# A change to a kernel

A Trainium2 kernel in Tile. Each change is traced through the code before it is run; then its result is given, and at the end why.

## The inputs

From the reference program:

~~~python
kernel_name = 'mk_xattn_seq_d1_seqx_r2_879c67'
_drawn_inputs = setup_inputs
def setup_inputs(seed: int=0):
    np.random.seed(seed)
    _w = jnp.asarray
    def _rec_inputs():
        import jax
        import jax.numpy as jnp
        _rk = jax.random.key(seed)
        x = 7.22e-05 + 1 * jax.random.normal(jax.random.fold_in(_rk, 1), (32, 256, 1024), jnp.float32)
        _lenS = 256 - jax.random.randint(jax.random.fold_in(_rk, 7), (32,), 0, max(1, 256 // 4) + 1, jnp.int32)
        _lenS2 = 256 - jax.random.randint(jax.random.fold_in(_rk, 8), (32,), 0, max(1, 256 // 4) + 1, jnp.int32)
        _ctx_2048P = jax.random.normal(jax.random.fold_in(_rk, 11), (32, 16, 1024), jnp.float32)
        _ctx_2048c = jax.random.dirichlet(jax.random.fold_in(_rk, 511), 0.3 * jnp.ones((16,), jnp.float32), (32, 256))
        _ctx_2048t = jnp.einsum('bsk,bkd->bsd', _ctx_2048c, _ctx_2048P)
        _ctx_2048t = _ctx_2048t * jax.lax.rsqrt(jnp.mean(jnp.square(_ctx_2048t)) + 1e-12) * 0.953939
        ctx_2048 = 4.13588e-05 + 0.999923 * (_ctx_2048t + 0.3 * jax.random.normal(jax.random.fold_in(_rk, 611), (32, 256, 1024), jnp.float32))
        return (x, ctx_2048)
    x, ctx_2048 = _rec_inputs()
    def _L0_xattn_setup():
        import jax, jax.numpy as jnp
        import numpy as np
        B, C, N = (8, 256, 1024)
        key = jax.random.key(seed)
        ks = jax.random.split(key, 7)
        s = 1.0 / np.sqrt(C)
        return {'x': jax.random.normal(ks[0], (B, C, N), dtype=jnp.float32), 'y': jax.random.normal(ks[1], (B, C, N), dtype=jnp.float32), 'w_qk': jax.random.normal(ks[2], (C, C), dtype=jnp.float32) * s, 'w_v': jax.random.normal(ks[3], (C, C), dtype=jnp.float32) * s, 'b_v': jax.random.normal(ks[4], (C,), dtype=jnp.float32) * s, 'w_t': jax.random.normal(ks[5], (C, C), dtype=jnp.float32) * s, 'b_t': jax.random.normal(ks[6], (C,), dtype=jnp.float32) * s}
    _L0_xattn_all = _L0_xattn_setup()
    _L0_xattn_in = {k: v for k, v in _L0_xattn_all.items() if k in ('w_qk', 'w_v', 'b_v', 'w_t', 'b_t')}
    del _L0_xattn_all
    return {'x': x, 'ctx_2048': ctx_2048, 'L0_xattn_w_qk': _L0_xattn_in['w_qk'], 'L0_xattn_w_v': _L0_xattn_in['w_v'], 'L0_xattn_b_v': _L0_xattn_in['b_v'], 'L0_xattn_w_t': _L0_xattn_in['w_t'], 'L0_xattn_b_t': _L0_xattn_in['b_t']}
def setup_inputs(seed=0):
    import zlib
    import numpy as np
    out = dict(_drawn_inputs(seed))
    spreads = {}
    factors = {}
    for name, (base, spread) in spreads.items():
        noise = np.random.default_rng([zlib.crc32(name.encode()), seed]).standard_normal(out[name].shape)
        drawn = base * np.exp(spread * noise) if base else spread * noise
        out[name] = jnp.asarray(drawn.astype(out[name].dtype))
    for name, factor in factors.items():
        out[name] = (out[name] * factor).astype(out[name].dtype)
    return out
~~~

## The kernel

This version passes the check below.

~~~python
from contextlib import ExitStack, nullcontext
import concourse.bass as bass
import concourse.tile as tile
from concourse import mybir
from concourse.bass import ts
from concourse.masks import make_identity
from concourse._compat import with_exitstack
F32 = mybir.dt.float32
AF = mybir.ActivationFunctionType
ALU = mybir.AluOpType
AX = mybir.AxisListType
@with_exitstack
def kernel_body(
    ctx: ExitStack,
    tc: tile.TileContext,
    x: bass.AP,
    y: bass.AP,
    w_qk: bass.AP,
    w_v: bass.AP,
    b_v: bass.AP,
    w_t: bass.AP,
    b_t: bass.AP,
    out: bass.AP,
):
    nc = tc.nc
    B, C, N = x.shape
    P = 128
    KC = C // P
    NT = N // P
    MB = 512
    MH = N // MB
    HT = NT // 2
    EPS = 1e-7
    G32 = 32
    NG = P // G32
    NB = N // G32
    BIG = 3.0e38
    const = ctx.enter_context(tc.tile_pool(name="const", bufs=1))
    xp = ctx.enter_context(tc.tile_pool(name="xp", bufs=2))
    yp = ctx.enter_context(tc.tile_pool(name="yp", bufs=1))
    ps_m = ctx.enter_context(tc.tile_pool(name="ps_m", bufs=8, space=bass.MemoryType.PSUM))
    class InOrder:
        def __init__(self, engine):
            self.engine = engine
            self.last = None
        def __getattr__(self, name):
            def call(*args, **kwargs):
                behind = nullcontext() if self.last is None else tc.issue_after(self.last.ins)
                with behind:
                    self.last = getattr(self.engine, name)(*args, **kwargs)
                return self.last
            return call
    pe, dve, act, pool = (InOrder(g) for g in (nc.tensor, nc.vector, nc.scalar, nc.gpsimd))
    def bank(name):
        return ps_m.tile([P, MB], F32, tag="m", name=name)
    loaded = {}
    def load(tag, b, pieces=1):
        from_, p = (x, xp) if tag == "x" else (y, yp)
        to = p.tile([P, KC, N], F32, tag=tag, name=f"{tag}_{b}")
        from_ = from_[b].rearrange("(k p) n -> p k n", p=P)
        W = KC // pieces
        for j in range(pieces):
            nc.sync.dma_start(to[:, ts(j, W)], from_[:, ts(j, W)])
        loaded[tag, b] = to
    def quarters(from_):
        return from_.rearrange("(k p) (h n) -> p k h n", p=P, h=MH)
    def corners(from_):
        q = quarters(from_)[:, 0, 0, :]
        return bass.AP(
            tensor=q.tensor, offset=q.offset, ap=[q.ap[0], [P * N + MB, 2], q.ap[-1]]
        )
    def accumulate(into, from_):
        return pool.dma_start(into, from_, accum_op=ALU.add)
    ep = ctx.enter_context(tc.tile_pool(name="ep", bufs=1))
    scratch = ep.tile([P, 3, HT, MB], F32, tag="et", name="scratch").rearrange(
        "p j t m -> p (j t) m"
    )
    def room(j):
        return scratch[:, j, : KC * C].rearrange("p (k c) -> p k c", k=KC)
    wqk, wv, wt = room(0), room(1), room(2)
    ident = scratch[:, 3, :P]
    bv = scratch[:, 4, :KC].rearrange("p (k o) -> p k o", o=1)
    bt = const.tile([P, KC, 1], F32, name="bt")
    nbt = const.tile([P, KC, 1], F32, name="nbt")
    uc = const.tile([P, 1, C], F32, name="uc")
    nc.sync.dma_start(wqk, w_qk.rearrange("(k p) c -> p k c", p=P))
    load("x", 0, KC)
    nc.sync.dma_start(wt, w_t.rearrange("(k p) c -> p k c", p=P))
    nc.sync.dma_start(bv, b_v.rearrange("(k p o) -> p k o", p=P, o=1))
    nc.sync.dma_start(wv, w_v.rearrange("(k p) c -> p k c", p=P))
    nc.sync.dma_start(bt, b_t.rearrange("(k p o) -> p k o", p=P, o=1))
    load("y", 0)
    zeros = const.tile([P, MB], F32, name="zeros")
    few = const.tile([P, P], F32, name="few")
    dve.memset(few, 0.0)
    dve.memset(zeros, 0.0)
    parts = const.tile([P, NB, NG + 1], F32, name="parts")
    dve.memset(parts[:, :, NG], EPS)
    idle = bank("idle")
    for _ in range(8):
        pe.matmul(idle[:, :P], few, few, start=True, stop=True)
    make_identity(nc, ident)
    def lefts(name, ps, sign=1.0):
        w = const.tile([P, KC, C], F32, name=name)
        for k in range(KC):
            act.mul(w[:, k, :], ps[k][:, :C], sign)
        sums = const.tile([P, 4, P], F32, name=f"{name}s")
        s1, s2, s3, s4 = (sums[:, j] for j in range(4))
        def stt(out_, block, factor, other, op):
            dve.scalar_tensor_tensor(out_, block, factor * sign, other, ALU.mult, op)
        p11, p12, p21 = ps[0][:, :P], ps[1][:, :P], ps[0][:, P:C]
        a11, a12, a21, a22 = w[:, 0, :P], w[:, 1, :P], w[:, 0, P:], w[:, 1, P:]
        stt(s1, p21, 1.0, a22, ALU.subtract)
        stt(s3, p11, 1.0, a21, ALU.subtract)
        stt(s2, p11, -1.0, s1, ALU.add)
        stt(s4, p12, 1.0, s2, ALU.add)
        return w, (a11, a12, s4, a22, s1, s2, s3)
    pg = [bank(f"pg_{i}") for i in range(KC)]
    for i in range(KC):
        for k in range(KC):
            pe.matmul(
                pg[i][:, :C], wqk[:, k, ts(i, P)], wqk[:, k, :], start=(k == 0), stop=(k == KC - 1)
            )
    _, g_left = lefts("g", pg, -1.0)
    def turned_weights():
        pt = [bank(f"pt_{i}") for i in range(KC)]
        for i in range(KC):
            for k in range(KC):
                pe.transpose(pt[i][:, ts(k, P)], wt[:, k, ts(i, P)], ident)
        return lefts("wtT", pt)
    def value_weights(wtT):
        pw = [bank(f"pw_{i}") for i in range(KC)]
        for i in range(KC):
            for k in range(KC):
                pe.matmul(
                    pw[i][:, :C], wv[:, k, ts(i, P)], wtT[:, k, :], start=(k == 0), stop=(k == KC - 1)
                )
        return lefts("wvtT", pw, -1.0)[1]
    bvb = scratch[:, 6, : KC * P].rearrange("p (k c) -> p k c", k=KC)
    def spread_bias():
        for k in range(KC):
            act.activation(bvb[:, k, :], few, AF.Identity, bias=bv[:, k, :], scale=1.0)
    def value_bias(wtT):
        pb = bank("pb")
        for k in range(KC):
            pe.matmul(
                pb[:, :C], bvb[:, k, :], wtT[:, k, :], start=(k == 0), stop=(k == KC - 1)
            )
        act.mul(uc[:, 0, :], pb[:, :C], -1.0)
        act.mul(nbt[:, :, 0], bt[:, :, 0], -1.0)
    up = ctx.enter_context(tc.tile_pool(name="up", bufs=2))
    one = ctx.enter_context(tc.tile_pool(name="one", bufs=1))
    cp = ctx.enter_context(tc.tile_pool(name="cp", bufs=2))
    sp = ctx.enter_context(tc.tile_pool(name="sp", bufs=4))
    def temp(tag, name):
        return cp.tile([P, MB], F32, tag=tag, name=name)
    def matmul(into, lhs, rhs, onto=False):
        pe.matmul(into, lhs, rhs, start=not onto, stop=True, skip_group_check=onto)
    def summed(tag, b):
        p = up if tag == "x" else one
        s = p.tile([P, 4, MB], F32, tag=f"{tag}s", name=f"{tag}s_{b}")
        t1, t3, t4, t2 = (s[:, j] for j in range(4))
        to = loaded[tag, b]
        b11, b12 = to[:, 0, ts(0, MB)], to[:, 0, ts(1, MB)]
        b21, b22 = to[:, 1, ts(0, MB)], to[:, 1, ts(1, MB)]
        if b == 0:
            pool.tensor_tensor(t1, b11, b12, ALU.add)
            pool.tensor_tensor(t2, b22, t1, ALU.add)
            pool.tensor_tensor(t3, b12, b22, ALU.add)
            pool.tensor_tensor(t4, b21, t2, ALU.add)
            steps = []
        else:
            from_ = (x if tag == "x" else y)[b]
            q = quarters(from_)
            nc.sync.dma_start(s[:, :2], q[:, 0, 1:2, :].to_broadcast([P, 2, MB]))
            nc.sync.dma_start(s[:, 2:], q[:, 1])
            steps = [
                lambda: accumulate(s[:, :2], corners(from_)),
                lambda: accumulate(s[:, 2:], s[:, 0:1].to_broadcast([P, 2, MB])),
                lambda: accumulate(t4, q[:, 1, 1]),
            ]
        return (b11, b21, b22, t4, t1, t2, t3), steps
    class Seven:
        def __init__(self, name, b):
            self.name = name
            self.b = b
        def bank(self, j):
            return bank(f"p{self.name}{j}_{self.b}")
        def kept(self, p, tag):
            s = temp(tag, f"{self.name}{tag}_{self.b}")
            act.copy(s, p)
            return s
        def p1(self):
            self.one = self.bank(1)
            self.product(self.one, 1)
            self.p1s = self.kept(self.one, "p1s")
        def p5(self):
            self.two = self.bank(5)
            self.product(self.two, 5)
            self.p5s = self.kept(self.two, "p5s")
        def p2(self):
            self.three = self.bank(2)
            self.product(self.three, 2)
        def p6(self):
            self.product(self.one, 6, True)
            self.w = self.kept(self.one, "w")
        def p3(self):
            self.product(self.two, 3, True)
        def p7(self):
            self.product(self.one, 7, True)
        def p4(self):
            self.product(self.one, 4, True)
        def c11(self):
            self.combine(0, 0, self.three, self.p1s, ALU.add)
        def c12(self):
            self.combine(0, 1, self.two, self.w, ALU.subtract)
        def c22(self):
            self.combine(1, 1, self.p5s, self.one, ALU.subtract)
    class Keys(Seven):
        def __init__(self, b, xr):
            super().__init__("g", b)
            self.xr = xr
            self.gx = one.tile([P, KC, N], F32, tag="gx", name=f"gx_{b}")
        def product(self, into, j, onto=False):
            matmul(into, g_left[j - 1], self.xr[j - 1], onto)
        def block(self, i, h):
            return self.gx[:, i, ts(h, MB)]
        def combine(self, i, h, in0, in1, op):
            dve.tensor_tensor(self.block(i, h), in0, in1, op)
        def c21(self):
            act.copy(self.block(1, 0), self.one)
        def factors(self):
            a11, a12, a21, a22 = (self.block(i, h) for h, i in ((0, 0), (0, 1), (1, 0), (1, 1)))
            gt = one.tile([P, 4, MB], F32, tag="gt", name=f"gt_{self.b}")
            s1, s2, s3, s4 = (gt[:, j] for j in range(4))
            pool.tensor_tensor(s1, a21, a22, ALU.subtract)
            pool.tensor_tensor(s2, s1, a11, ALU.subtract)
            steps = [
                lambda: pool.tensor_tensor(s4, s2, a12, ALU.add),
                lambda: pool.tensor_tensor(s3, a11, a21, ALU.subtract),
            ]
            return (a11, a12, s4, a22, s1, s2, s3), steps
    class Values(Seven):
        def __init__(self, b, xr):
            super().__init__("u", b)
            self.xr = xr
            self.ut = up.tile([P, NT, C], F32, tag="ut", name=f"ut_{b}")
        def product(self, into, j, onto=False):
            for t in range(HT):
                pe.matmul(
                    into[:, ts(t, P)],
                    self.xr[j - 1][:, ts(t, P)],
                    u_left[j - 1],
                    start=(t == 0 and not onto),
                    stop=(t == HT - 1),
                    skip_group_check=True,
                )
        def tiles(self, p):
            return p.rearrange("p (t c) -> p t c", t=HT)
        def block(self, i, h):
            return self.ut[:, h * HT : h * HT + HT, ts(i, P)]
        def combine(self, i, h, in0, in1, op):
            dve.tensor_tensor(self.block(i, h), self.tiles(in0), self.tiles(in1), op)
        def c21(self):
            act.copy(self.block(1, 0), self.tiles(self.one))
        def bias(self):
            accumulate(self.ut, uc.to_broadcast([P, NT, C]))
        def factors(self):
            us = up.tile([P, 4, HT, P], F32, tag="us", name=f"us_{self.b}")
            s1, s2, s3, s4 = (us[:, j] for j in range(4))
            a11, a12, a21, a22 = (self.block(i, h) for i in range(2) for h in range(2))
            steps = [
                lambda: pool.tensor_tensor(s1, a21, a22, ALU.add),
                lambda: pool.tensor_tensor(s2, s1, a11, ALU.subtract),
                lambda: pool.tensor_tensor(s3, a11, a21, ALU.subtract),
                lambda: pool.tensor_tensor(s4, a12, s2, ALU.subtract),
            ]
            return (a11, a12, s4, a22, s1, s2, s3), steps
    class Energy(Seven):
        def __init__(self, b, t, lhs, rhs):
            super().__init__("e", f"{b}_{t}")
            self.t = t
            self.lhs, self.rhs = lhs, rhs
            self.ends = {}
        def product(self, into, j, onto=False):
            matmul(into, self.rhs[j - 1][:, ts(self.t, P)], self.lhs[j - 1], onto)
        def combine(self, i, h, in0, in1, op):
            n = h * HT + self.t
            nm = sp.tile([P, 1], F32, tag=f"nm{i}", name=f"nm_{self.b}_{h}_{i}")
            dve.tensor_tensor_reduce(
                out=e[:, n, ts(i, MB)],
                in0=in0 if h == 0 else in1,
                in1=in1 if h == 0 else in0,
                scale=1.0,
                scalar=self.ends.get(h, BIG if h == 0 else -BIG),
                op0=op,
                op1=ALU.min if h == 0 else ALU.max,
                accum_out=nm,
            )
            if (i, h) == (1, 1):
                bias = sp.tile([P, 1], F32, tag="bias", name=f"bias_{self.b}")
                dve.tensor_scalar(bias, nm, -1.0, None, ALU.mult)
                nm = bias
            self.ends[h] = nm
        def c21(self):
            self.combine(1, 0, self.one, zeros, ALU.add)
        def exp(self, h):
            n = h * HT + self.t
            rs = sp.tile([P, 1], F32, tag="rs", name=f"rs_{self.b}_{h}")
            act.activation(
                e[:, n, :], e[:, n, :], AF.Exp, bias=self.ends[h], scale=2.0 * h - 1.0, accum_out=rs
            )
            self.rs = rs
        def scale(self, h):
            n = h * HT + self.t
            ri = sp.tile([P, 1], F32, tag=f"ri{n}", name=f"ri_{self.b}_{h}")
            dve.reciprocal(ri, self.rs)
            scales[n] = ri
        def share(self, h):
            n = h * HT + self.t
            self.scale(h)
            dve.scalar_tensor_tensor(acc, e[:, n, :], scales[n], acc, ALU.mult, ALU.add)
    class Attention(Seven):
        def __init__(self, b, xr, ur):
            super().__init__("o", b)
            self.xr, self.ur = xr, ur
            self.left = []
            et = ep.tile([P, 3, HT, MB], F32, tag="et", name=f"et_{b}")
            self.b11, self.b12 = e[:, :HT, ts(0, MB)], e[:, :HT, ts(1, MB)]
            self.b21, self.b22 = e[:, HT:, ts(0, MB)], e[:, HT:, ts(1, MB)]
            self.t1, self.t2, self.t4 = (et[:, j] for j in range(3))
            self.t3 = self.t1
            self.er = self.b11, self.b21, self.b22, self.t4, self.t1, self.t2, self.t3
        def normal(self, half, h, part=None):
            tiles = range(half * HT, half * HT + HT)
            for n in tiles if part is None else tiles[2 * part : 2 * part + 2]:
                cols = e[:, n, ts(h, MB)]
                dve.scalar_tensor_tensor(
                    cols, cols, scales[n], rc[:, ts(h, MB)], ALU.mult, ALU.mult
                )
        def mix(self, out_, in0, in1, op, part=None):
            for j in range(HT // 2) if part is None else (part,):
                two = ts(j, 2)
                dve.tensor_tensor(out_[:, two], in0[:, two], in1[:, two], op)
        def xpart(self, into, j, onto=False):
            pe.matmul(
                into, t_left[j - 1], self.xr[j - 1], start=not onto, stop=False, skip_group_check=True
            )
        def epart(self, into, j, tiles=range(HT)):
            for t in tiles:
                pe.matmul(
                    into,
                    self.ur[j - 1][:, t],
                    self.er[j - 1][:, t],
                    start=False,
                    stop=(t == HT - 1),
                    skip_group_check=True,
                )
        def biased(self, p, tag, bias):
            s = temp(tag, f"o{tag}_{self.b}")
            act.activation(s, p, AF.Identity, bias=bias, scale=1.0)
            return s
        def store(self, i, h, ot):
            nc.sync.dma_start(out[self.b, ts(i, P), ts(h, MB)], ot)
        def combine(self, i, h, in0, in1, op):
            z = temp("z", f"z_{self.b}_{i}_{h}")
            dve.tensor_tensor(z, in0, in1, op)
            self.left.append((i, h, z))
        def put(self):
            i, h, z = self.left.pop(0)
            xt = loaded["x", self.b]
            dve.scalar_tensor_tensor(z, z, 0.0, xt[:, i, ts(h, MB)], ALU.max, ALU.add)
            self.store(i, h, z)
        def c21(self):
            z = temp("z", f"z_{self.b}_1_0")
            act.activation(z, self.one, AF.Relu, bias=bt[:, 1, :], scale=1.0)
            dve.tensor_tensor(z, z, loaded["x", self.b][:, 1, ts(0, MB)], ALU.add)
            self.store(1, 0, z)
        def begin(self):
            self.one, self.two, self.three = self.bank(1), self.bank(5), self.bank(2)
            self.xpart(self.one, 1)
            self.xpart(self.two, 5)
            self.xpart(self.three, 2)
        def run(self, u, before=None):
            self.normal(0, 0)
            self.normal(1, 0)
            for j in range(HT // 2):
                self.normal(0, 1, j)
                self.mix(self.t1, self.b11, self.b12, ALU.add, j)
            if u:
                u.c22()
            if before:
                before.put()
                before.c21()
            self.normal(1, 1)
            self.mix(self.t2, self.t1, self.b22, ALU.subtract)
            self.epart(self.one, 1)
            self.p1s = self.biased(self.one, "p1s", bt[:, 0, :])
            self.epart(self.three, 2)
            self.epart(self.two, 5)
            self.p5s = self.biased(self.two, "p5s", bt[:, 1, :])
            self.xpart(self.one, 6, True)
            if u:
                u.p4()
                u.c21()
                u.c11()
                u.c12()
            self.c11()
            self.put()
            self.xpart(self.two, 3, True)
            self.epart(self.two, 3, (0, 1))
            self.epart(self.one, 6)
            self.w = self.biased(self.one, "w", nbt[:, 0, :])
            self.mix(self.t3, self.b12, self.b22, ALU.subtract)
            self.mix(self.t4, self.b21, self.t2, ALU.subtract)
            self.epart(self.two, 3, (2,))
            if u:
                self.epart(self.two, 3, (3,))
                self.c12()
        def end(self):
            self.xpart(self.one, 4, True)
            self.epart(self.one, 4)
        def finish(self):
            xb = temp("op1s", f"xb_{self.b}")
            act.activation(
                xb, loaded["x", self.b][:, 1, ts(0, MB)], AF.Identity, bias=bt[:, 1, :], scale=1.0
            )
            self.xpart(self.one, 7, True)
            self.epart(self.one, 7)
            self.epart(self.two, 3, (3,))
            self.c22()
            self.put()
            self.c12()
            self.put()
            self.end()
            z = temp("z", f"z_{self.b}_1_0")
            dve.scalar_tensor_tensor(z, self.one, nbt[:, 1, :], xb, ALU.max, ALU.add)
            self.store(1, 0, z)
    def columns(b):
        dve.tensor_reduce(
            parts[:, :, 0],
            acc.rearrange("p (j r) -> p j r", r=G32),
            AX.X,
            ALU.add,
            apply_transpose=True,
        )
    def moved(out_, in_):
        dve.tensor_reduce(out_, in_.unsqueeze(2), AX.X, ALU.add)
    def inverse(b):
        sc = one.tile([P, NB, 1], F32, tag="sc", name=f"sc_{b}")
        s = sc[:, :, 0]
        for a in range(1, NG):
            moved(parts[:G32, :, a], parts[ts(a, G32), :, 0])
        dve.tensor_reduce(s[:G32], parts[:G32], AX.X, ALU.add)
        dve.reciprocal(s[:G32], s[:G32])
        moved(s[G32 : 2 * G32], s[:G32])
        moved(s[2 * G32 :], s[: 2 * G32])
        rc = one.tile([P, NB, G32], F32, tag="rc", name=f"rc_{b}")
        dve.transpose(rc.rearrange("p j r -> p (j r)"), sc.to_broadcast([P, NB, G32]))
        return rc.rearrange("p j r -> p (j r)")
    scales = {}
    load("x", 1)
    xr, _ = summed("x", 0)
    g = Keys(0, xr)
    g.p1()
    g.p5()
    g.p2()
    g.c11()
    g.p6()
    wtT, t_left = turned_weights()
    spread_bias()
    g.p3()
    g.c12()
    g.p7()
    g.c22()
    u_left = value_weights(wtT)
    g.p4()
    g.c21()
    rhs, _ = summed("y", 0)
    lhs, gsteps = g.factors()
    for step in gsteps:
        step()
    gsteps = []
    xn, xsteps = summed("x", 1)
    xsteps[0]()
    u = Values(0, xr)
    u.p1()
    u.p5()
    value_bias(wtT)
    u.p2()
    u.c11()
    u.p6()
    u.p3()
    u.c12()
    u.p7()
    u.c22()
    before = None
    for b in range(B):
        more = b + 1 < B
        pair = []
        for t in range(HT):
            now = Energy(b, t, lhs, rhs)
            pair.append(now)
            now.p1()
            if t > 0:
                pair[t - 1].exp(1)
            now.p5()
            if t == 0:
                if b == 0:
                    u.p4()
                    u.c21()
                    u.bias()
                    xsteps[1]()
                    xsteps[2]()
                elif more:
                    before.end()
                    before.c21()
                    load("x", b + 1)
                e = ep.tile([P, NT, N], F32, tag="e", name=f"e_{b}")
                acc = one.tile([P, N], F32, tag="acc", name=f"acc_{b}")
                ur, usteps = u.factors()
                for step in usteps[:1] + gsteps + usteps[1:]:
                    step()
            if t > 1:
                pair[t - 2].share(0)
            if t == 0:
                now.p6()
            now.p2()
            now.c11()
            if t == 1:
                pair[0].scale(1)
            if t > 1:
                pair[t - 1].share(1)
            if t > 0:
                now.p6()
            if t == 1:
                act.activation(acc, e[:, HT, :], AF.Copy, scale=scales[HT])
            if t > 0:
                pair[t - 1].p4()
                pair[t - 1].c21()
                pair[t - 1].exp(0)
            now.p3()
            now.c12()
            now.p7()
            now.c22()
            if more and b > 0:
                if t == 0:
                    xn, xsteps = summed("x", b + 1)
                else:
                    xsteps[t - 1]()
        last = pair[-1]
        if more:
            g = Keys(b + 1, xn)
            g.p1()
        last.exp(1)
        if more:
            g.p5()
        else:
            before.xpart(before.one, 7, True)
        pair[2].share(0)
        last.p4()
        last.c21()
        last.share(1)
        if more:
            load("y", b + 1)
            rhs, ysteps = summed("y", b + 1)
            g.p6()
        else:
            before.epart(before.one, 7)
        last.exp(0)
        if more:
            g.p2()
            g.c11()
            g.p3()
        else:
            now = Attention(b, xr, ur)
            now.begin()
        last.share(0)
        columns(b)
        if more:
            g.p7()
            g.c12()
            g.c22()
            un = Values(b + 1, xn)
            un.p1()
            un.p5()
            un.p2()
            un.p6()
        else:
            before.c22()
        rc = inverse(b)
        if more:
            un.p3()
            g.p4()
            g.c21()
            un.p7()
            lhs, gsteps = g.factors()
        if more:
            now = Attention(b, xr, ur)
            now.begin()
            ysteps[0]()
            now.run(un)
            if b + 2 < B:
                now.xpart(now.one, 7, True)
                now.epart(now.one, 7)
                now.c22()
                now.put()
            now.put()
            ysteps[1]()
            un.bias()
            ysteps[2]()
            before = now
            xr, u = xn, un
        else:
            before.end()
            now.run(None, before)
            now.finish()
_INS = [
    "x", "ctx_2048", "L0_xattn_w_qk", "L0_xattn_w_v", "L0_xattn_b_v", "L0_xattn_w_t", "L0_xattn_b_t",
]
_OUTS = [((32, 256, 1024), "float32")]
def kernel(**inputs):
    import numpy as _np
    import concourse.bacc as _bacc
    import concourse.tile as _tile
    from concourse import mybir as _mybir
    from concourse.bass_utils import run_bass_kernel_spmd as _run
    nc = _bacc.Bacc("TRN2", target_bir_lowering=False, num_devices=1)
    arrays, args = {}, []
    for name in _INS:
        a = _np.ascontiguousarray(inputs[name])
        arrays[f"in_{name}_dram"] = a
        args.append(nc.dram_tensor(f"in_{name}_dram", a.shape, _mybir.dt.from_np(a.dtype), kind="ExternalInput").ap())
    for i, (shape, dtype) in enumerate(_OUTS):
        dt = _mybir.dt.from_np(_np.dtype(dtype))
        args.append(nc.dram_tensor(f"out_{i}_dram", shape, dt, kind="ExternalOutput").ap())
    with _tile.TileContext(nc) as tc:
        kernel_body(tc, *args)
    r = _run(nc, [arrays], core_ids=[0])
    got = tuple(r.results[0][f"out_{i}_dram"] for i in range(len(_OUTS)))
    return got[0]
~~~

## The check

Each version is built for the chip and then run in the instruction-level simulator with its race detector on. The run must end, and the outputs must be finite and agree with the reference within bounds. A version can fail by a data race, a semaphore race, a deadlock, NaN or inf, wrong values, a read of memory that it has not written, or a refusal by the build. The simulator fills memory that was never written with NaN and refuses most reads of bytes that still belong to an earlier tile. Tile gives a tile its slot at its first write; tiles of one tag take their slots in the order in which the code first writes them, while other ready work may be reordered; a deadlock over slots is found when the kernel is built.

## Change 1, to the kernel above

~~~diff
--- before.py
+++ after.py
@@ -82,7 +82,8 @@
     bv = scratch[:, 4, :KC].rearrange("p (k o) -> p k o", o=1)
     bt = const.tile([P, KC, 1], F32, name="bt")
     nbt = const.tile([P, KC, 1], F32, name="nbt")
-    uc = const.tile([P, 1, C], F32, name="uc")
+    bu = const.tile([P, KC, 1], F32, name="bu")
+    nbu = const.tile([P, KC, 1], F32, name="nbu")
     nc.sync.dma_start(wqk, w_qk.rearrange("(k p) c -> p k c", p=P))
     load("x", 0, KC)
     nc.sync.dma_start(wt, w_t.rearrange("(k p) c -> p k c", p=P))
@@ -94,6 +95,7 @@
     few = const.tile([P, P], F32, name="few")
     dve.memset(few, 0.0)
     dve.memset(zeros, 0.0)
+    behind = const.tile([P, 1], F32, name="behind")
     parts = const.tile([P, NB, NG + 1], F32, name="parts")
     dve.memset(parts[:, :, NG], EPS)
     idle = bank("idle")
@@ -136,17 +138,19 @@
                     pw[i][:, :C], wv[:, k, ts(i, P)], wtT[:, k, :], start=(k == 0), stop=(k == KC - 1)
                 )
         return lefts("wvtT", pw, -1.0)[1]
-    bvb = scratch[:, 6, : KC * P].rearrange("p (k c) -> p k c", k=KC)
-    def spread_bias():
-        for k in range(KC):
-            act.activation(bvb[:, k, :], few, AF.Identity, bias=bv[:, k, :], scale=1.0)
     def value_bias(wtT):
         pb = bank("pb")
-        for k in range(KC):
-            pe.matmul(
-                pb[:, :C], bvb[:, k, :], wtT[:, k, :], start=(k == 0), stop=(k == KC - 1)
-            )
-        act.mul(uc[:, 0, :], pb[:, :C], -1.0)
+        for i in range(KC):
+            for k in range(KC):
+                pe.matmul(
+                    pb[:, i : i + 1],
+                    wtT[:, k, ts(i, P)],
+                    bv[:, k, :],
+                    start=(k == 0),
+                    stop=(k == KC - 1),
+                )
+        act.mul(nbu[:, :, 0], pb[:, :KC], 1.0)
+        act.mul(bu[:, :, 0], pb[:, :KC], -1.0)
         act.mul(nbt[:, :, 0], bt[:, :, 0], -1.0)
     up = ctx.enter_context(tc.tile_pool(name="up", bufs=2))
     one = ctx.enter_context(tc.tile_pool(name="one", bufs=1))
@@ -244,29 +248,35 @@
         def __init__(self, b, xr):
             super().__init__("u", b)
             self.xr = xr
-            self.ut = up.tile([P, NT, C], F32, tag="ut", name=f"ut_{b}")
+            self.ut = up.tile([P, KC, MH, MB], F32, tag="ut", name=f"ut_{b}")
         def product(self, into, j, onto=False):
-            for t in range(HT):
-                pe.matmul(
-                    into[:, ts(t, P)],
-                    self.xr[j - 1][:, ts(t, P)],
-                    u_left[j - 1],
-                    start=(t == 0 and not onto),
-                    stop=(t == HT - 1),
-                    skip_group_check=True,
-                )
-        def tiles(self, p):
-            return p.rearrange("p (t c) -> p t c", t=HT)
+            matmul(into, u_left[j - 1], self.xr[j - 1], onto)
+        def bias(self, tag):
+            return {"p1s": bu[:, 0, :], "w": nbu[:, 0, :], "p5s": bu[:, 1, :]}[tag]
+        def kept(self, p, tag):
+            s = temp(tag, f"u{tag}_{self.b}")
+            act.activation(s, p, AF.Identity, bias=self.bias(tag), scale=1.0)
+            return s
         def block(self, i, h):
-            return self.ut[:, h * HT : h * HT + HT, ts(i, P)]
+            return self.ut[:, i, h]
         def combine(self, i, h, in0, in1, op):
-            dve.tensor_tensor(self.block(i, h), self.tiles(in0), self.tiles(in1), op)
+            dve.tensor_tensor(self.block(i, h), in0, in1, op)
         def c21(self):
-            act.copy(self.block(1, 0), self.tiles(self.one))
-        def bias(self):
-            accumulate(self.ut, uc.to_broadcast([P, NT, C]))
+            act.activation(self.block(1, 0), self.one, AF.Identity, bias=bu[:, 1, :], scale=1.0)
+        def turn(self):
+            turned = one.tile([P, KC * MH, NG, P], F32, tag="turned", name=f"turned_{self.b}")
+            for i in range(KC):
+                for h in range(MH):
+                    dve.transpose(
+                        turned[:, i * MH + h].rearrange("p g (c t) -> p g t c", t=HT),
+                        self.block(i, h).rearrange("p (g k t) -> p g t k", g=NG, t=HT),
+                    )
+            to = self.ut.rearrange("p i h (a c) -> p (i h) a c", a=NG)
+            for a in range(NG):
+                for g in range(NG):
+                    nc.sync.dma_start(to[ts(g, G32), :, a, :], turned[ts(a, G32), :, g, :])
         def factors(self):
-            us = up.tile([P, 4, HT, P], F32, tag="us", name=f"us_{self.b}")
+            us = up.tile([P, 4, MB], F32, tag="us", name=f"us_{self.b}")
             s1, s2, s3, s4 = (us[:, j] for j in range(4))
             a11, a12, a21, a22 = (self.block(i, h) for i in range(2) for h in range(2))
             steps = [
@@ -275,7 +285,10 @@
                 lambda: pool.tensor_tensor(s3, a11, a21, ALU.subtract),
                 lambda: pool.tensor_tensor(s4, a12, s2, ALU.subtract),
             ]
-            return (a11, a12, s4, a22, s1, s2, s3), steps
+            return [
+                f.rearrange("p (c t) -> p t c", t=HT)
+                for f in (a11, a12, s4, a22, s1, s2, s3)
+            ], steps
     class Energy(Seven):
         def __init__(self, b, t, lhs, rhs):
             super().__init__("e", f"{b}_{t}")
@@ -283,7 +296,8 @@
             self.lhs, self.rhs = lhs, rhs
             self.ends = {}
         def product(self, into, j, onto=False):
-            matmul(into, self.rhs[j - 1][:, ts(self.t, P)], self.lhs[j - 1], onto)
+            queries = self.rhs[j - 1].rearrange("p (k t) -> p t k", t=HT)[:, self.t]
+            matmul(into, queries, self.lhs[j - 1], onto)
         def combine(self, i, h, in0, in1, op):
             n = h * HT + self.t
             nm = sp.tile([P, 1], F32, tag=f"nm{i}", name=f"nm_{self.b}_{h}_{i}")
@@ -417,6 +431,7 @@
             if u:
                 self.epart(self.two, 3, (3,))
                 self.c12()
+                u.turn()
         def end(self):
             self.xpart(self.one, 4, True)
             self.epart(self.one, 4)
@@ -468,12 +483,12 @@
     g.c11()
     g.p6()
     wtT, t_left = turned_weights()
-    spread_bias()
     g.p3()
     g.c12()
     g.p7()
     g.c22()
     u_left = value_weights(wtT)
+    value_bias(wtT)
     g.p4()
     g.c21()
     rhs, _ = summed("y", 0)
@@ -486,7 +501,6 @@
     u = Values(0, xr)
     u.p1()
     u.p5()
-    value_bias(wtT)
     u.p2()
     u.c11()
     u.p6()
@@ -509,7 +523,7 @@
                 if b == 0:
                     u.p4()
                     u.c21()
-                    u.bias()
+                    u.turn()
                     xsteps[1]()
                     xsteps[2]()
                 elif more:
@@ -519,7 +533,9 @@
                 e = ep.tile([P, NT, N], F32, tag="e", name=f"e_{b}")
                 acc = one.tile([P, N], F32, tag="acc", name=f"acc_{b}")
                 ur, usteps = u.factors()
-                for step in usteps[:1] + gsteps + usteps[1:]:
+                if before is not None:
+                    pool.tensor_copy(behind, before.t4[:, HT - 1, :1])
+                for step in gsteps + usteps:
                     step()
             if t > 1:
                 pair[t - 2].share(0)
@@ -607,7 +623,6 @@
                 now.put()
             now.put()
             ysteps[1]()
-            un.bias()
             ysteps[2]()
             before = now
             xr, u = xn, un
~~~

### Trace

1. Hunks in order.
- `uc` goes; `bu`, `nbu` `[P,2,1]` and `behind` `[P,1]` join `const`.
- `bvb`/`spread_bias` go. `value_bias` writes two columns of `pb`, then `nbu`, `bu`, `nbt`.
- `Values`: `ut` becomes `[P,2,2,512]` channel-major. `product`, `kept`, `c21`, `block` and `combine` change. `turn` adds tag `turned` in pool `one`, 4 DVE transposes and 16 sync DMAs. `us` becomes `[P,4,512]`; the factors are strided views.
- `Energy.product` takes every fourth query column.
- `run` calls `u.turn()`; `value_bias` moves up; batch 0 calls `u.turn()`; the Pool step order changes and a copy into `behind` is added; `un.bias()` goes.

2. Space, since `turned` adds 4·4·128·4 = 8192 bytes. Bytes per partition, small tiles rounded to 32:
- `const`: five small tiles 160, zeros 2048, few 512, parts 640, three `lefts` of 4096 = 12288; total 15648.
- `xp` 16384, `yp` 8192, `ep` 24576+32768 = 57344.
- `up` 2·(8192·3) = 49152.
- `one`: ys, gx, gt, turned 4·8192 = 32768, acc 4096, rc 4096, sc 128; total 41088.
- `cp`: p1s, p5s, w, z, op1s, 5·2·2048 = 20480.
- `sp`: 12 tags·4·32 = 1536.

The sum is 209824. The Trainium skill's SBUF page gives 224 KiB less 16 KiB of scratch, about 208 KiB. It fits with about 3,000 bytes spare.

3. Bias columns. `wtT[:, k, ts(i, P)]` is `[128,128]` and `bv[:, k, :]` is `[128,1]`, so `pb[:, i]` is the sum over k of w_t·b_v for channel block i, the value the old `pb` held along its free axis. Can the i=1 `start` destroy column 0? The skill's PSUM page says a first matmul clears bits over the bank, never data; column 0's group has already had its k=1 matmul, so nothing accumulates there afterwards. ACT reads `pb[:, :KC]`, both columns written. PE reads `bv` from SBUF fp32, and the output is fp32 in PSUM, legal.

4. Is `pb` at its new place supplied? `wtT` comes from `turned_weights()` earlier, `bv` and `bt` from sync DMAs issued at the top. Banks: idle, pg0, pg1, g1, g5, g2, pt0, pt1 fill eight; pw0, pw1 and pb take slots of idle, pg0 and pg1, whose readers (`lefts("g", ...)`) precede on ACT and DVE. The only g bank still wanted is `g.one`. No slot cycle. `scratch` is released earlier than before, and `bvb` has no remaining reader.

5. Bias signs. `u_left` is built with sign -1, so u needs -pb, which is `bu`; `nbu` is +pb. c11 = three + (p1 + bu0): +bu0. c12 = two - (w + nbu0): +bu0. c22 = (p5 + bu1) - one: +bu1. c21 takes `bias=bu[:, 1, :]`. All four blocks get -pb exactly once. The raw `one` and `two` banks accumulate on without bias, since `kept` writes only the SBUF temp. The tags passed are exactly `p1s`, `w`, `p5s`, so the dictionary never misses.

6. New product: `matmul(into, u_left[j - 1], self.xr[j - 1], onto)` gives channels on partitions and 512 positions on the free axis, a transpose of the old product. One fp32 bank. The first call has start=True, and the `onto` calls add over the same columns, whose bits p1 or p5 set. Block (i,h) is channel block i, position half h, as in the old layout.

7. `turn` by numbers. Input `(g k t)` is position g·128+4k+t, viewed as g,t,k; output `(c t)` viewed g,t,c. Each 32-column run is one transpose block: turned[32a+k, g, 4c+t] = ut[32a+c, 128g+4k+t]. First: a=0,g=0,k=1,t=2,c=3 gives turned[1,0,14] = ut[3,6]. Middle: a=2,g=1,k=5,t=0,c=7 gives turned[69,1,28] = ut[71,148]. Last: turned[127,3,127] = ut[127,511]. Both patterns have three free dimensions and 512 elements, and the innermost count is 32, so block boundaries match.

8. DMA: `to[ts(g, G32), :, a, :]` from `turned[ts(a, G32), :, g, :]`, both `[32,4,128]`. Result: ut'[32g+k, ih, 128a+4c+t] = u[channel 32a+c, position 4(32g+k)+t]. With p=32g+k and c'=32a+c, column 4c'+t holds channel c', position 4p+t. Sixteen pairs cover all 128 partitions and all 512 columns of every block. Partitions come only from dim 0 on each side.

9. Does attention agree with that permutation? `"p (c t) -> p t c"` makes `ur[..][:, t]` hold position 4p+t at partition p. `Energy` takes `"p (k t) -> p t k"` at t, so row k of `e[:, h*HT+t]` is position 4k+t of half h. Same order. Row scales live on that partition; column sums run over all rows and ignore their order; columns m come from `lhs`, untouched. `xpart` and the stores use natural columns. The factor adds are elementwise over consistently permuted blocks, so the permutation survives them.

10. Overwriting `ut` in place: a DMA for one (a,g) touches all four ih blocks, while transposes read them. The DMAs read all four `turned[:, ih]`, so they need all four transposes, and every transpose read of `ut` ends before that. ACT's c21 write is read by a transpose first. Tile derives each RAW and WAR edge by access, including the Pool and PE reads after the DMAs.

11. Are all blocks written before `turn`? In `run`: `u.c22()`, then `u.p4() u.c21() u.c11() u.c12()`, then `u.turn()`. In batch 0: c11, c12, c22 before the loop, `u.p4() u.c21()` just before. The last batch passes u=None, so no turn, and its own `ut` was turned in batch B-2's run.

12. Slots: `turned_1` waits for the DMAs that read `turned_0`, which depend only on earlier work. `ut_{b+1}` first written at `un.c22()` needs `ut_{b-1}`, last read by `before.end()` at t=0 of batch b, earlier in code. Sync DMAs of `turn` precede later stores and wait on nothing behind them.

13. Pool: `before.t4[:, HT - 1, :1]` is `[P,1]` of `et_{b-1}`, written by `mix(self.t4, ...)` in the previous `run`. Is the slot still its own? `et_b` is first written inside `now.run` of batch b, later in code. At b=7 that is also true: `before.end()` still reads t4 afterwards. At b=0 `before` is None and the copy is skipped. `behind` has no reader. The local `behind` in `InOrder` does not collide. Its DVE producer does not depend on this batch's Pool work, so no cycle.

14. `gsteps + usteps`: s4 and s3 of `gt` arrive before p3 and p7 read them; s2 was made in `factors`. `us` s1 precedes s2, and s2 precedes s4. Earlier Pool accumulations (`ysteps`) stand ahead and depend on none of these.

15. Weighing: no fault found. The riskiest new access is the in-place rewrite of `ut` by 16 DMAs from the strided transposes; `to[ts(g, G32), :, a, :], turned[ts(a, G32), :, g, :]` closes it, with query order matched by `"p (k t) -> p t k"`. The remaining risk is the builder's acceptance of the three-dimensional transpose pattern and the 3 KiB of spare space. A pass is forecast.

Verdict before the run: it passes the check (chance of passing: 87 in 100).

### Result

The version passed the check. It also gave the right result on a Trainium2 chip.

## Why change 1 passed

A near version read memory that it had not written, or went out of bounds:

~~~text
RuntimeError: Attempt to read data for sbuf tensor bu_73 (id: 9) accessed memory that's uninitialized
~~~

From that version to this one:

~~~diff
--- before.py
+++ after.py
@@ -489,4 +489,5 @@
     g.c22()
     u_left = value_weights(wtT)
+    value_bias(wtT)
     g.p4()
     g.c21()
@@ -501,5 +502,4 @@
     u.p1()
     u.p5()
-    value_bias(wtT)
     u.p2()
     u.c11()
~~~

The easiest place to break is the new read of `bu`. `u.p1()` calls `kept`, whose `act.activation(s, p, AF.Identity, bias=self.bias(tag), scale=1.0)` reads `bu[:, 0, :]`, and `u.p5()` reads `bu[:, 1, :]`. The only writer is `act.mul(bu[:, :, 0], pb[:, :KC], -1.0)` in `value_bias`. The line that keeps it right is `value_bias(wtT)` directly after `u_left = value_weights(wtT)`, ahead of `u = Values(0, xr)`. Tile orders a read behind writes already traced; it cannot supply one that the code issues later.

The near version kept the call after `u.p5()`, so both `kept` calls came before the only write. Its message names `bu_73` as uninitialized; the instruction is not named, but the read in `u.p1()` is the likely one. The old kernel could use that place because `kept` was a plain `act.copy` and the bias entered only at `u.bias()`, after `value_bias`. The rule, that never-written memory may as a rule not be read, comes from the check's description and the message.

The permutation is the other risk: `"p (c t) -> p t c"` and `"p (k t) -> p t k"` both make tile t hold position 4p+t.

The trace in hindsight. The forecast was right. One statement in step 13 is false: `B` comes from `x.shape` and is 32, so the last batch is b=31, not b=7. At b=7 `before.end()` is issued before the copy into `behind`; only at b=31 does it come afterwards. The conclusion stands, because `et_b` is first written in `now.run` of batch b, later in the code. Steps 7 to 9 decided most of it: recounted, the transposes and DMAs put position 4p+t on partition p, as the exponentials need. Step 2's total of 209824 bytes, about 3,000 below about 212,800, recounts too.

The gap is the access that broke the near version. Step 4 asks who supplies `pb`, `bv` and `bt` at the new place, and step 5 checks the signs, but no step asks whether `bu` is written before `u.p1()` reads it. Step 15 names the in-place rewrite of `ut` as riskiest instead. The result settles its two open doubts, the builder's acceptance of the transpose pattern and the spare space.

To carry over. When a bias moves from a late separate add into the `activation` that evacuates a product, find the first call that now reads the bias tile and check that its only writer is issued earlier in the code.
